# A GpSimd memset ahead of each row gather in `ring`, to pace the indirect DMAs of all three passes

A Trainium2 kernel in raw Bass, reviewed for correctness before it was run.

## The reference

~~~python
import numpy as np
import jax
import jax.numpy as jnp
def _softmax(x, axis=-1):
    return jax.nn.softmax(x, axis=axis)
def _gelu(x):
    return jax.nn.gelu(x, approximate=True)
def _silu(x):
    return jax.nn.silu(x)
def _sigmoid(x):
    return jax.nn.sigmoid(x)
def _layernorm(x, axis=-1, eps=1e-05):
    m = jnp.mean(x, axis=axis, keepdims=True)
    v = jnp.var(x, axis=axis, keepdims=True)
    return (x - m) / jnp.sqrt(v + eps)
def _scatter_add(tgt, idx, src, axis=0):
    return tgt.at[idx].add(src)
def _segment_sum(src, seg, n):
    return jax.ops.segment_sum(src, seg, n)
kernel_name = 'mk_gnn_resnorm_d2_gnn_r8_989f23'
def setup_inputs(seed: int=0):
    np.random.seed(seed)
    _w = jnp.asarray
    def _rec_inputs():
        import jax
        import jax.numpy as jnp
        _gk = jax.random.key(seed)
        x = -0.000202 + 1 * jax.random.normal(jax.random.fold_in(_gk, 1), (12500, 64), jnp.float32)
        src = jax.random.randint(jax.random.fold_in(_gk, 2), (400000,), 0, 12500, jnp.int32)
        dst = jnp.minimum((12500 * jax.random.uniform(jax.random.fold_in(_gk, 3), (400000,)) ** 2.0).astype(jnp.int32), 99999)
        _o = jnp.argsort(dst, stable=True)
        src = src[_o]
        dst = dst[_o]
        edge_attr_64 = -8.16379e-05 + 0.999858 * jax.random.normal(jax.random.fold_in(_gk, 11), (400000, 64), jnp.float32)
        return (x, src, dst, edge_attr_64)
    x, src, dst, edge_attr_64 = _rec_inputs()
    def _L0_gnn_setup():
        import jax, jax.numpy as jnp
        import numpy as np
        N_NODES = 12500
        N_EDGES = 156250
        D_IN = 64
        D_HID = 64
        D_OUT = 64
        def sage_conv(x, src, dst, W_l, b_l, W_r, n_nodes):
            msgs = x[src]
            agg = jax.ops.segment_sum(msgs, dst, num_segments=n_nodes)
            cnt = jax.ops.segment_sum(jnp.ones((src.shape[0],), x.dtype), dst, num_segments=n_nodes)
            mean = agg / jnp.maximum(cnt, 1.0)[:, None]
            return mean @ W_l.T + b_l + x @ W_r.T
        key = jax.random.key(seed)
        k1, k2, k3, k4, k5, k6, k7 = jax.random.split(key, 7)
        x = jax.random.normal(k1, (N_NODES, D_IN), dtype=jnp.float32)
        edge_index = jax.random.randint(k2, (2, N_EDGES), 0, N_NODES, dtype=jnp.int64)
        s1 = 1.0 / np.sqrt(D_IN)
        s2 = 1.0 / np.sqrt(D_HID)
        W1_l = jax.random.uniform(k3, (D_HID, D_IN), jnp.float32, -s1, s1)
        b1_l = jnp.zeros((D_HID,), jnp.float32)
        W1_r = jax.random.uniform(k4, (D_HID, D_IN), jnp.float32, -s1, s1)
        W2_l = jax.random.uniform(k5, (D_OUT, D_HID), jnp.float32, -s2, s2)
        b2_l = jnp.zeros((D_OUT,), jnp.float32)
        W2_r = jax.random.uniform(k6, (D_OUT, D_HID), jnp.float32, -s2, s2)
        return {'x': x, 'edge_index': edge_index, 'W1_l': W1_l, 'b1_l': b1_l, 'W1_r': W1_r, 'W2_l': W2_l, 'b2_l': b2_l, 'W2_r': W2_r}
    _L0_gnn_all = _L0_gnn_setup()
    _L0_gnn_in = {k: v for k, v in _L0_gnn_all.items() if k in ('W1_l', 'b1_l', 'W1_r', 'W2_l', 'b2_l', 'W2_r')}
    del _L0_gnn_all
    def _L1_gnn_setup():
        import jax, jax.numpy as jnp
        import numpy as np
        N = 6250
        EG = 200000
        IN = 64
        OUT = 64
        H = 4
        D = OUT // H
        key = jax.random.key(seed)
        ks = jax.random.split(key, 12)
        s = 1.0 / np.sqrt(IN)
        return {'x': jax.random.normal(ks[0], (N, IN), jnp.float32), 'edge_attr': jax.random.normal(ks[1], (EG, IN), jnp.float32), 'edge_index': jax.random.randint(ks[2], (2, EG), 0, N, jnp.int32), 'Wq': jax.random.uniform(ks[3], (OUT, IN), jnp.float32, -s, s), 'bq': jax.random.uniform(ks[4], (OUT,), jnp.float32, -s, s), 'Wk': jax.random.uniform(ks[5], (OUT, IN), jnp.float32, -s, s), 'bk': jax.random.uniform(ks[6], (OUT,), jnp.float32, -s, s), 'We': jax.random.uniform(ks[7], (OUT, IN), jnp.float32, -s, s), 'be': jax.random.uniform(ks[8], (OUT,), jnp.float32, -s, s), 'Wv': jax.random.uniform(ks[9], (OUT, IN), jnp.float32, -s, s), 'bv': jax.random.uniform(ks[10], (OUT,), jnp.float32, -s, s)}
    _L1_gnn_all = _L1_gnn_setup()
    _L1_gnn_in = {k: v for k, v in _L1_gnn_all.items() if k in ('Wq', 'bq', 'Wk', 'bk', 'We', 'be', 'Wv', 'bv')}
    del _L1_gnn_all
    return {'x': x, 'src': src, 'dst': dst, 'edge_attr_64': edge_attr_64, 'L0_gnn_W1_l': _L0_gnn_in['W1_l'], 'L0_gnn_b1_l': _L0_gnn_in['b1_l'], 'L0_gnn_W1_r': _L0_gnn_in['W1_r'], 'L0_gnn_W2_l': _L0_gnn_in['W2_l'], 'L0_gnn_b2_l': _L0_gnn_in['b2_l'], 'L0_gnn_W2_r': _L0_gnn_in['W2_r'], 'L1_gnn_Wq': _L1_gnn_in['Wq'], 'L1_gnn_bq': _L1_gnn_in['bq'], 'L1_gnn_Wk': _L1_gnn_in['Wk'], 'L1_gnn_bk': _L1_gnn_in['bk'], 'L1_gnn_We': _L1_gnn_in['We'], 'L1_gnn_be': _L1_gnn_in['be'], 'L1_gnn_Wv': _L1_gnn_in['Wv'], 'L1_gnn_bv': _L1_gnn_in['bv']}
def reference(x, src, dst, edge_attr_64, L0_gnn_W1_l, L0_gnn_b1_l, L0_gnn_W1_r, L0_gnn_W2_l, L0_gnn_b2_l, L0_gnn_W2_r, L1_gnn_Wq, L1_gnn_bq, L1_gnn_Wk, L1_gnn_bk, L1_gnn_We, L1_gnn_be, L1_gnn_Wv, L1_gnn_bv):
    import jax
    import jax.numpy as jnp
    def _L0_gnn_ref(x, edge_index, W1_l, b1_l, W1_r, W2_l, b2_l, W2_r):
        import jax, jax.numpy as jnp
        import numpy as np
        N_NODES = 12500
        N_EDGES = 156250
        D_IN = 64
        D_HID = 64
        D_OUT = 64
        def sage_conv(x, src, dst, W_l, b_l, W_r, n_nodes):
            msgs = x[src]
            agg = jax.ops.segment_sum(msgs, dst, num_segments=n_nodes)
            cnt = jax.ops.segment_sum(jnp.ones((src.shape[0],), x.dtype), dst, num_segments=n_nodes)
            mean = agg / jnp.maximum(cnt, 1.0)[:, None]
            return mean @ W_l.T + b_l + x @ W_r.T
        src, dst = (edge_index[0], edge_index[1])
        n = x.shape[0]
        h = sage_conv(x, src, dst, W1_l, b1_l, W1_r, n)
        h = jax.nn.relu(h)
        out = sage_conv(h, src, dst, W2_l, b2_l, W2_r, n)
        return out
    def _L1_gnn_ref(x, edge_attr, edge_index, Wq, bq, Wk, bk, We, be, Wv, bv):
        import jax, jax.numpy as jnp
        import numpy as np
        N = 6250
        EG = 200000
        IN = 64
        OUT = 64
        H = 4
        D = OUT // H
        n = x.shape[0]
        Qh = (x @ Wq.T + bq).reshape(n, H, D)
        Kh = (x @ Wk.T + bk).reshape(n, H, D)
        Vh = (x @ Wv.T + bv).reshape(n, H, D)
        Ee = (edge_attr @ We.T + be).reshape(-1, H, D)
        src = edge_index[0]
        dst = edge_index[1]
        score = (Kh[src] * Qh[dst] * (1.0 / np.sqrt(D)) * Ee).sum(-1)
        score = jnp.exp(jnp.clip(score, -5.0, 5.0))
        msg = Vh[src] * score[..., None]
        wV = jax.ops.segment_sum(msg, dst, num_segments=n)
        return wV.reshape(n, H * D)
    edge_index = jnp.stack([src, dst])
    x = _layernorm(x + _L0_gnn_ref(x, edge_index, L0_gnn_W1_l, L0_gnn_b1_l, L0_gnn_W1_r, L0_gnn_W2_l, L0_gnn_b2_l, L0_gnn_W2_r), axis=-1)
    x = _layernorm(x + _L1_gnn_ref(x, edge_attr_64, edge_index, L1_gnn_Wq, L1_gnn_bq, L1_gnn_Wk, L1_gnn_bk, L1_gnn_We, L1_gnn_be, L1_gnn_Wv, L1_gnn_bv), axis=-1)
    return x
_drawn_inputs = setup_inputs
def setup_inputs(seed=0):
    import zlib
    import numpy as np
    out = dict(_drawn_inputs(seed))
    spreads = {'L0_gnn_b1_l': (0.0, 0.1), 'L0_gnn_b2_l': (0.0, 0.1)}
    factors = {'L1_gnn_bq': 4.152, 'L1_gnn_bk': 3.528, 'L1_gnn_be': 3.456}
    for name, (base, spread) in spreads.items():
        noise = np.random.default_rng([zlib.crc32(name.encode()), seed]).standard_normal(out[name].shape)
        drawn = base * np.exp(spread * noise) if base else spread * noise
        out[name] = jnp.asarray(drawn.astype(out[name].dtype))
    for name, factor in factors.items():
        out[name] = (out[name] * factor).astype(out[name].dtype)
    return out
~~~

## The kernel before

This version passed the check below.

Parts that the change does not touch are left out, as marked.

~~~python
from contextlib import ExitStack
import numpy as np
import concourse.bass as bass
from concourse import mybir
F32 = mybir.dt.float32
BF16 = mybir.dt.bfloat16
F16 = mybir.dt.float16
I32 = mybir.dt.int32
ALU = mybir.AluOpType
ACT = mybir.ActivationFunctionType
AX = mybir.AxisListType.X
ENG = mybir.EngineType
P = 128
D = 64
HEADS = 4
HD = D // HEADS
K = 5
SLOTS = 5
SPLIT = 3
ROW = SPLIT * D
PAIRS = -(-K // 2)
CH = 7
SUBS = 5
EE_A, EE_B = 3, 2
AHEAD = 2
SUM_SLOTS = SLOTS - 1
BEHIND = 2
FREE = SLOTS - 1
W = 10
NUMBERS = 4
PARTS = ((0, 3), (3, 5))
EPS = 1e-5
def program(nc, x, edges, dst, W1l, b1, W1r, W2l, b2, W2r, Wq, bq, Wk, bk, We, be, Wv, bv, edge_attr, out):
    N = x.shape[0]
    E = dst.shape[0]
    NB = -(-N // P)
    FULL = N // P
    REST = N - FULL * P
    GE = P * K
    G = E // GE
    TURNS = G // SLOTS
    BIG = TURNS // SUBS
    RING = SUBS * SLOTS
    CHUNKS = NB // CH
    WIDE = TURNS // 15 * 15
    ZEROED = NB // (BIG - 1)
    GC = TURNS
    GS = G - GC
    SUM_RING = SUBS * SUM_SLOTS
    ROWS = SUBS * W
    HALF = NB // 2
# ... lines 52 to 55 left out
    h_rows = nc.dram_tensor("h_rows", (NB * P, D), F32, kind="Internal").ap()
    kv_rows = nc.dram_tensor("kv_rows", (NB * P, 2 * D), F32, kind="Internal").ap()
    ee_rows = nc.dram_tensor("ee_rows", (G, P, K * D), F32, kind="Internal").ap()
    be_dram = nc.dram_tensor("be_dram", (SPLIT, D), BF16, kind="Internal").ap()
    span_dram = nc.dram_tensor("span_dram", (4, TURNS, SLOTS), I32, kind="Internal").ap()
    with ExitStack() as ctx:
        def sb(name, shape, dt):
            return ctx.enter_context(nc.sbuf_tensor(name, shape, dt))
        def psum(name, shape, dt=F32):
            return ctx.enter_context(nc.psum_tensor(name, shape, dt))
        def sem(name):
            return ctx.enter_context(nc.semaphore(name))
# ... lines 68 to 71 left out
        degree = sb("degree", [P, NB], F32)
        src_ids = sb("src_ids", [P, RING, K], I32)
        dst_ids = sb("dst_ids", [P, (G + AHEAD) * K], I32)
        counted_src = sb("counted_src", [P, GC * K], I32)
        kv = sb("kv", [P, SLOTS, K, 2 * D], F32)
        kv_space = kv[:].rearrange("p u k f -> p (u k f)")
        sum_rows = kv_space[:, 0:(SLOTS + 1) * K * (D + 1)].rearrange("p (u k f) -> p u k f", u=SLOTS + 1, k=K)
        tiles_a, tiles_b = ((end - first) * EE_A for first, end in PARTS)
        sums_space = node_q[:].rearrange("p b f -> p (b f)").bitcast(F32)
        at = EE_A * 2 * PAIRS * D
        attr = sums_space[:, 0:at].rearrange("p (i f) -> p i f", i=EE_A)
        edge_space = sb("edge_space", [P, max(tiles_b, SLOTS) * K * D], F32)
        ee_out = (sums_space[:, at:at + tiles_a * K * D].rearrange("p (i f) -> p i f", i=tiles_a),
                  edge_space[:, 0:tiles_b * K * D].rearrange("p (i f) -> p i f", i=tiles_b))
        at += tiles_a * K * D
        counts = sums_space[:, at:at + NB * ROWS].rearrange("p (b r) -> p b r", b=NB)
        many = sums_space[:, at:at + NB * W]
        many16 = sums_space[:, at + NB * W:at + 3 * NB * W // 2].bitcast(F16)
        assert at + NB * ROWS <= NB * ROW // 2
        ee_in = edge_space[:, 0:SLOTS * K * D].rearrange("p (u k f) -> p u k f", u=SLOTS, k=K)
        hot = sb("hot", [P, SLOTS, K, P], BF16)
        attention_space = sb("attention_space", [P, K * P // 2 + K * D], F32)
        hotT = attention_space[:, 0:K * P // 2].bitcast(BF16).rearrange("p (k n) -> p k n", k=K)
        kqe = attention_space[:, K * P // 2:].rearrange("p (k f) -> p k f", k=K)
        attrT = sb("attrT", [P, PAIRS, P], F32)
        q_block = sb("q_block", [P, ROW], BF16)
        score = sb("score", [P, K * HEADS], F32)
        clipped = sb("clipped", [P, K * HEADS], F32)
        message = sb("message", [P, SLOTS, K, D], F32)
        def as_hots(tile, first):
            return tile[:, first:first + K * P].rearrange("p (k n) -> p k n", k=K)
        early, late = hot[:].rearrange("p u k n -> p (u k n)").bitcast(F32), message[:].rearrange("p u k d -> p (u k d)")
        sum_hot = (as_hots(early, 0), as_hots(early, K * P), as_hots(late, 0), as_hots(late, K * P))
        sum_hot_x = as_hots(kv_space, (SLOTS + 1) * K * (D + 1))
        assert (SLOTS + 1) * K * (D + 1) + K * P <= SLOTS * K * 2 * D
        place_hot = early[:, 2 * K * P:].bitcast(BF16).rearrange("p (k n) -> p k n", k=K)
        between = sb("between", [P, K * NB * W // 2], F32)
        pair_hot = between[:].bitcast(BF16).rearrange("p (k n) -> p k n", k=K)
        row_hots = (as_hots(between, 0), as_hots(between, K * P))
        spare_at = [2 * K * P]
        def spare(count, dt=F32):
            spare_at[0] += count
            assert spare_at[0] <= SLOTS * K * D
            part = late[:, spare_at[0] - count:spare_at[0]]
            return part if dt == F32 else part.bitcast(dt)
        place, pair, offset, beyond = (spare(SUBS * K) for _ in range(4))
        place_i, block_i, ring_src = (spare(SUBS * K, I32) for _ in range(3))
        outside = spare(2 * K).rearrange("p (m k) -> p m k", m=2)
        row_place = spare(3 * SUBS).rearrange("p (m s) -> p m s", m=3)
        row_node = spare(SUBS)
        rows = spare(D + 1)
        at = EE_A * 2 * PAIRS * D + tiles_a * K * D + NB * ROWS
        window = sums_space[:, at:at + 2 * GC].rearrange("p (m g) -> p m g", m=2)
        assert at + 2 * GC <= NB * ROW // 2
        after_h = node_h[:].rearrange("p b f -> p (b f)")
        hot32 = after_h[:, 0:SLOTS * K * P].rearrange("p (u k n) -> p u k n", u=SLOTS, k=K)
        at = SLOTS * K * P
        hot32_x = after_h[:, at:at + K * P].rearrange("p (k n) -> p k n", k=K)
        at += K * P
        hot_x = after_h[:, at:at + K * P // 2].bitcast(BF16).rearrange("p (k n) -> p k n", k=K)
        at += K * P // 2
        hotT_x = after_h[:, at:at + K * P // 2].bitcast(BF16).rearrange("p (k n) -> p k n", k=K)
        at += K * P // 2
        q_block_x = after_h[:, at:at + ROW // 2].bitcast(BF16)
        assert at + ROW // 2 <= NB * D
        squares = after_h[:, NB * D:].rearrange("p (b f) -> p b f", b=NB)
        stage = between[:, 0:CH * 2 * D].rearrange("p (i f) -> p i f", i=CH)
        stageT = between[:, CH * 2 * D:CH * 4 * D].rearrange("p (i f) -> p i f", i=CH)
        mid = between[:, CH * 4 * D:CH * 5 * D].rearrange("p (i f) -> p i f", i=CH)
        assert 2 * D == P and CH * 5 * D <= K * NB * W // 2
        total = sb("total", [P, 2, CH], F32)
        raw_queries = message[:].rearrange("p u k d -> p (u k d)")[:, 0:3 * CH * D].rearrange("p (a i f) -> p a i f", a=3, i=CH)
        assert 3 * CH <= SLOTS * K
        var = sb("var", [P, NB], F32)
        std = sb("std", [P, NB], F32)
        ident = sb("ident", [P, P], F32)
        ident16 = sb("ident16", [P, P], BF16)
        iota = sb("iota", [P, P], BF16)
        base = sb("base", [P, NB], F32)
        assert 10 * D <= CH * 2 * D
        w_in = stage[0:D].rearrange("p i f -> p (i f)")[:, 0:10 * D].rearrange("p (w f) -> p w f", w=10)
        w1 = sb("w1", [P, D], F32)
        w2 = sb("w2", [P, D], F32)
        wkvq = sb("wkvq", [D + 1, 3 * D], F32)
        we2 = sb("we2", [P, 2 * D], F32)
        be_parts = sb("be_parts", [P, 2 * PAIRS, D], BF16)
        be_row = sb("be_row", [1, 2, D], F32)
        be_split = sb("be_split", [1, SPLIT, D], BF16)
        ones16 = sb("ones16", [P, P], BF16)
        unused = sb("unused", [P, 1], F32)
        zero = sb("zero", [P, 1], F32)
        zeros16 = sb("zeros16", [P, K * D], BF16)
        bias = sb("bias", [P, 2, D], F32)
        span = sb("span", [TURNS, 5, SLOTS], I32)
        dst_all = node_h[0:TURNS].rearrange("p b f -> p (b f)").bitcast(I32)[:, 0:SLOTS * GE].rearrange(
            "p (r e) -> p r e", r=SLOTS)
        later = node_h[0:1].rearrange("p b f -> p (b f)")
        srow = later[:, 0:3 * (G + 1)].rearrange("p (m g) -> p m g", m=3)
        at = 3 * (G + 1)
        irow = later[:, at:at + 4 * G].bitcast(I32).rearrange("p (m g) -> p m g", m=4)
        at += 4 * G
        before = later[:, at:at + G + 1].bitcast(I32)
        at += G + 1
        srow_s = later[:, at:at + 3 * (GS + 1)].rearrange("p (m g) -> p m g", m=3)
        at += 3 * (GS + 1)
        before_s = later[:, at:at + GS + 1].bitcast(I32)
        at += GS + 1
        crow = later[:, at:at + 8 * (GC + 1)].rearrange("p (m g) -> p m g", m=8)
        at += 8 * (GC + 1)
        crow_i = later[:, at:at + 2 * GC].bitcast(I32).rearrange("p (m g) -> p m g", m=2)
        at += 2 * GC
        window_row = later[:, at:at + 2 * GC].rearrange("p (m g) -> p m g", m=2)
        assert at + 2 * GC <= NB * 2 * D
        table = sb("table", [1, G + 8], I32)
        tables = attention_space[0:1].bitcast(I32)
        sum_table, counted_table = tables[:, 0:GS + 8], tables[:, GS + 8:GS + 8 + GC]
        assert GS + 8 + GC <= K * P // 2 + K * D
        ps_sum = psum("ps_sum", [P, 512])
        ps_t = psum("ps_t", [P, 1024])
        ps_e = psum("ps_e", [P, 512])
        ps_hot32 = psum("ps_hot32", [P, 512])
        ps_hot = ps_hot32[:].bitcast(BF16)
        ps_q = psum("ps_q", [P, 512])
        ps_kv = psum("ps_kv", [P, 1024])
        ps_query = (ps_q, ps_kv[:, 512:1024], ps_q, ps_kv[:, 512:1024], ps_e)
        ps_main = [bank[:, half * (D + 1):(half + 1) * (D + 1)] for bank in (ps_sum, ps_q) for half in range(2)]
        ps_extra = ps_kv[:, 0:512]
        ps_further = ps_hot32[:, 0:D + 1]
        ps_rows = ps_kv[0:ROWS, 0:D + 1]
        ps_counts = (ps_kv[:, 0:HALF * W], ps_kv[:, 512:512 + HALF * W])
        ps_windows = (ps_kv[:, 0:SUBS * (D + 1)].rearrange("p (s f) -> p s f", s=SUBS),
                      ps_kv[:, 512:512 + SUBS * (D + 1)].rearrange("p (s f) -> p s f", s=SUBS))
        numbers = ps_t[:, 512:1024].bitcast(F16)[:, 0:NB * W]
        sum_columns = numbers[:, 0:P]
        assert W * NB >= P
        columns = ps_t[:, 896:1024]
        weight = ps_t[:, 0:K * HEADS]
        kq = ps_t[:, 64:64 + K * D].rearrange("p (k f) -> p k f", k=K)
        assert CH * P <= 896
        HALVES = ((0, 4), (4, CH))
        kvq_parts = [(0, 2, ps_kv[:, 0:512]), (2, 2, ps_kv[:, 512:1024]), (4, 2, ps_e[:]), (6, 1, ps_hot32[:])]
        assert sum(count for _, count, _ in kvq_parts) == CH
        def halves_of(banks):
            return [(first, end, bank[:, 0:(end - first) * P]) for (first, end), bank in zip(HALVES, banks)]
        one_banks = (halves_of((ps_t[:, 0:512], ps_sum[:])), halves_of((ps_kv[:, 0:512], ps_kv[:, 512:1024])))
        one_products = (ps_q, ps_e)
        turned_rows = (stageT, stage)
        two_banks = (ps_t[:, 0:512], ps_t[:, 512:1024], ps_sum[:])
        two_order = []
        for c in range(-1, CHUNKS + 1):
            two_order += [("normed", c - 1, half) for half in range(2) if 0 <= c - 1]
            two_order += [("rows", c + 1, half) for half in range(2) if c + 1 < CHUNKS]
        def two_use(kind, c, half):
            at = two_order.index((kind, c, half))
            first, end = HALVES[half]
            return at, two_banks[at % 3][:, 0:(end - first) * P]
        x_in = sem("x_in")
        w_landed = sem("w_landed")
        dst_landed = sem("dst_landed")
        consts = sem("consts")
        wT = sem("wT")
        w_ready = sem("w_ready")
        setup = sem("setup")
        span_ready = sem("span_ready")
        span_stored = sem("span_stored")
        span_landed = sem("span_landed")
        table_ready = sem("table_ready")
        idents = sem("idents")
        windows_ready, windows_spread = sem("windows_ready"), sem("windows_spread")
        be_ready, be_stored, be_landed = sem("be_ready"), sem("be_stored"), sem("be_landed")
        ids_in, dst_in = sem("ids_in"), sem("dst_in")
        attr_in = sem("attr_in")
        ee_turned, ee_copied, ee_made, ee_parts = sem("ee_turned"), sem("ee_copied"), sem("ee_made"), sem("ee_parts")
        ee_stored = sem("ee_stored")
        block = ctx.enter_context(nc.Block())
        def hold(engine):
            engine.nop(nofuse=True)
        class Pass:
            def __init__(self, name):
                self.got = [sem(f"{name}_got{u}") for u in range(SLOTS)]
                self.hot = sem(f"{name}_hot")
                self.summed = sem(f"{name}_summed")
                self.step = sem(f"{name}_step")
                self.added = sem(f"{name}_added")
                if name != "att":
# ... lines 257 to 259 left out
                    self.o_got, self.o_hot, self.o_summed, self.o_added, self.o_step = (
                        sem(f"{name}_o_{n}") for n in ("got", "hot", "summed", "added", "step"))
                    self.number = sem(f"{name}_number")
                else:
# ... lines 264 to 336 left out
        def _(sp):
            first_sources = PARTS[0][1] * SUM_SLOTS
            sp.dma_start(src_ids[:, 0:first_sources, :], edges_v[:, GC:GC + first_sources, 0:K]).then_inc(ids_in, 16)
            dst_v = dst.rearrange("(q r e) -> q r e", q=TURNS, r=SLOTS)
            for first, end in ((0, WIDE), (WIDE, TURNS)):
# ... lines 342 to 353 left out
            def load_sources(part, ring, landed, slots, first_group):
                sp.wait_ge(ids_in, 16 * landed)
                first, end = PARTS[part]
                sp.dma_start(src_ids[:, first * slots:end * slots, :],
                             edges_v[:, bass.ds(ring * (SUBS * slots) + (first_group + first * slots), (end - first) * slots), 0:K]).then_inc(ids_in, 16)
            def load_destinations(first, count):
# ... lines 360 to 368 left out
            def feed_sums(p, phase, first_e, per):
                def refill(j, T, ring, rings, following, sources):
                    if following:
                        e = first_e + (T * SUBS + j + 1) * per
                        sp.wait_ge(ee_turned, e)
                        load_attr(e, per)
                    for part, (_, end) in enumerate(PARTS):
                        if j + 1 == end:
                            sp.wait_ge(p.summed, (T * SUBS + end) * SUM_SLOTS + FREE)
                            if sources:
                                load_sources(part, ring, 2 * (phase * BIG + rings) + part, SUM_SLOTS, GC)
                if phase:
                    sp.wait_ge(ee_turned, first_e)
                load_attr(first_e, per)
                with sp.Fori(0, BIG - 2) as T:
                    if not phase:
                        sp.wait_ge(dst_in, T * (16 * 3) + 16 * 6)
                        load_edges(T + 2)
                    for j in range(SUBS):
                        refill(j, T, T + 1, T + 1, True, True)
                if not phase:
                    sp.wait_ge(dst_in, 16 * 3 * BIG)
                    sp.dma_start(dst_ids[:, G * K:].rearrange("p (g k) -> p g k", g=AHEAD), edges_v[:, 0:AHEAD, K:2 * K]).then_inc(dst_in, 16)
                for T in (BIG - 2, BIG - 1):
                    for j in range(SUBS):
                        refill(j, T, (T + 1) % BIG, T + 1, T * SUBS + j + 1 < TURNS, not (phase and T == BIG - 1))
                if phase:
                    for part in range(len(PARTS)):
                        load_sources(part, 0, 2 * (2 * BIG) + part, SLOTS, 0)
            def feed_attention(p):
                sp.wait_ge(ee_stored, 16 * 2 * BIG * len(PARTS) + 16)
                def products(t):
                    for part, (first, end) in enumerate(PARTS):
                        sp.wait_ge(p.message, t * SLOTS + end)
                        sp.dma_start(ee_in[:, first:end].rearrange("p u k f -> p u (k f)"),
                                     ee_v[:, bass.ds(t * SLOTS + first, end - first), :]).then_inc(p.ee[part], 16)
                products(0)
                with sp.Fori(0, BIG - 1) as T:
                    for j in range(SUBS):
                        products(T * SUBS + j + 1)
                        for part, (_, end) in enumerate(PARTS):
                            if j + 1 == end:
                                load_sources(part, T + 1, 2 * (2 * BIG + T + 1) + part, SLOTS, 0)
                with sp.Fori(TURNS - SUBS + 1, TURNS) as t:
                    products(t)
            load_edges(0)
            sp.wait_ge(be_ready, 1)
            sp.dma_start(be_dram.rearrange("s d -> (s d)").rearrange("(o f) -> o f", o=1), be_split[:].rearrange("o s d -> o (s d)")).then_inc(be_stored, 16)
            sp.wait_ge(be_stored, 16)
            for i in range(2 * PAIRS):
                sp.dma_start(be_parts[0:SPLIT, i, :], be_dram).then_inc(be_landed, 16)
            load_sources(1, 0, 1, SUM_SLOTS, GC)
            sp.wait_ge(dst_in, 16 * 3)
            load_edges(1)
            feed_sums(sum_x, 0, 0, EE_A)
            store_rows(d_one, h_rows_v, node_h[:, :, D:2 * D], 1)
            feed_sums(sum_h, 1, EE_A * TURNS, EE_B)
            store_rows(d_kvq, kv_rows_v, node_h, len(kvq_parts))
            feed_attention(att)
            with sp.Fori(0, CHUNKS - 1) as c:
                sp.wait_ge(d_end.normed, c + 1)
                sp.dma_start(out_full[:, bass.ds(c * CH, CH), :], node_x[:, bass.ds(c * CH, CH), D:2 * D]).then_inc(d_end.stored, 16)
            sp.wait_ge(d_end.normed, CHUNKS)
            sp.dma_start(out_full[:, (CHUNKS - 1) * CH:FULL, :], node_x[:, (CHUNKS - 1) * CH:FULL, D:2 * D]).then_inc(d_end.stored, 16)
            sp.dma_start(out[FULL * P:N, :], node_x[0:REST, FULL, D:2 * D]).then_inc(d_end.stored, 16)
            sp.wait_ge(d_end.stored, 16 * (CHUNKS + 1))
        @block.gpsimd
        def _(pool):
            nc.gpsimd.memset(ident[:], 0.0).then_inc(idents, 1)
            pool.wait_ge(idents, 1)
            nc.gpsimd.affine_select(out=ident[:], in_=ident[:], compare_op=ALU.not_equal, fill=1.0, base=0,
                                    pattern=[[-1, P]], channel_multiplier=1).then_inc(idents, 1)
            nc.gpsimd.iota(iota[:], pattern=[[1, P]], base=0, channel_multiplier=0,
                           allow_small_or_imprecise_dtypes=True).then_inc(idents, 1)
            nc.gpsimd.iota(base[:], pattern=[[P, NB]], base=0, channel_multiplier=0,
                           allow_small_or_imprecise_dtypes=True).then_inc(idents, 1)
            nc.gpsimd.iota(row_place[:, 0, :], pattern=[[-W, SUBS]], base=0, channel_multiplier=1,
                           allow_small_or_imprecise_dtypes=True).then_inc(idents, 1)
            nc.gpsimd.iota(many, pattern=[[1, NB * W]], base=0, channel_multiplier=0,
                           allow_small_or_imprecise_dtypes=True).then_inc(idents, 1)
            def gather(p, through, phase, table_rows, into, width):
                def row_gather(into_slot, ids, got):
                    nc.gpsimd.indirect_dma_start(
                        out=into_slot, out_offset=None, in_=table_rows, in_offset=bass.IndirectOffsetOnAxis(ap=ids, axis=0),
                    ).then_inc(got, 16)
                def beyond_windows(T, j):
                    skipped, _, _, some = counted_words(ENG.Pool, T * SUBS + j, 1)[0]
                    with pool.If(some):
                        pool.wait_ge(p.number, T * NUMBERS + NUMBERS)
                        pool.wait_ge(p.o_added, skipped * NB + 1)
                        hold(pool)
                        for k in range(K):
                            row_gather(into[:, SLOTS, k, 0:width], ring_src[:, j * K + k:j * K + k + 1], p.o_got)
                def ring(T, first_slots_free, slots):
                    for j in range(SUBS):
                        for part, (first, _) in enumerate(PARTS):
                            if j == first:
                                pool.wait_ge(ids_in, T * (16 * len(PARTS)) + 16 * (phase * BIG * len(PARTS) + part + 1))
                        for u in range(slots):
                            at = j * slots + u
                            if not (first_slots_free and at < SLOTS):
                                pool.wait_ge(through, T * (SUBS * slots) + at + 1)
                                hold(pool)
                            if phase < 2 and at in beyond_at:
                                if first_slots_free and at == min(beyond_at):
                                    pool.wait_ge(table_ready, 1)
                                beyond_windows(T, beyond_at[at])
                            for k in range(K):
                                row_gather(into[:, at % SLOTS, k, 0:width], src_ids[:, at, k:k + 1], p.got[at % SLOTS])
                if phase == 2:
                    with pool.Fori(0, BIG) as T:
                        ring(T, False, SLOTS)
                elif phase:
                    with pool.Fori(0, BIG) as T:
                        ring(T, False, SUM_SLOTS)
                else:
                    ring(0, True, SUM_SLOTS)
                    with pool.Fori(1, BIG) as T:
                        ring(T, False, SUM_SLOTS)
            def scale(c, d):
                pool.wait_ge(d.rooted, c + 1)
                z = node_x[:, c * CH:(c + 1) * CH, D:2 * D]
                nc.gpsimd.tensor_tensor(z, z, over_features(std[:, c * CH:(c + 1) * CH]), ALU.mult).then_inc(d.normed, 1)
            def split_queries(c):
                raw, rest = raw_queries[:, c % 2], raw_queries[:, 2]
                into = node_q[:, c * CH:(c + 1) * CH, :]
                pool.wait_ge(d_kvq.read, c + 1)
                nc.gpsimd.tensor_copy(into[:, :, 0:D], raw).then_inc(split_step, 1)
                pool.wait_ge(split_step, 3 * c + 1)
                nc.gpsimd.tensor_tensor(rest, raw, into[:, :, 0:D], ALU.subtract).then_inc(split_step, 1)
                pool.wait_ge(split_step, 3 * c + 2)
                nc.gpsimd.tensor_copy(into[:, :, D:2 * D], rest).then_inc(split_step, 1)
                pool.wait_ge(split_step, 3 * c + 3)
                nc.gpsimd.tensor_tensor(into[:, :, 2 * D:], rest, into[:, :, D:2 * D], ALU.subtract).then_inc(split_done, 1)
                pool.wait_ge(split_done, c + 1)
            gather(sum_x, sum_x.summed, 0, x, sum_rows, D)
            pool.wait_ge(d_one.stored, 16 * CHUNKS)
            gather(sum_h, sum_h.summed, 1, h_rows, sum_rows, D)
            for c in range(CHUNKS):
                scale(c, d_two)
                if c > 0:
                    split_queries(c - 1)
            split_queries(CHUNKS - 1)
            pool.wait_ge(d_kvq.stored, 16 * CHUNKS)
            gather(att, att.message, 2, kv_rows, kv, 2 * D)
            for c in range(CHUNKS):
                scale(c, d_end)
        @block.tensor
        def _(pe):
            pe.wait_ge(idents, 2)
            pe.wait_ge(w_landed, 16 * 15)
            nc.tensor.transpose(ps_t[:, 0:D], w_in[:, 0:2, :].rearrange("p a b -> p (a b)"), ident[0:D, 0:D])
            nc.tensor.transpose(ps_t[:, D:2 * D], w_in[:, 2:4, :].rearrange("p a b -> p (a b)"), ident[0:D, 0:D])
            nc.tensor.transpose(ps_t[:, 2 * D:3 * D], w_in[:, 7:9, :].rearrange("p a b -> p (a b)"), ident[0:D, 0:D])
            for i in range(3):
                last = nc.tensor.transpose(ps_t[0:D, 512 + i * D:512 + (i + 1) * D], w_in[:, 4 + i, :], ident[0:D, 0:D])
            last.then_inc(wT, 1)
            pe.wait_ge(w_ready, 1)
            pe.wait_ge(windows_ready, 1)
            nc.tensor.matmul(ps_e[:, 0:2 * GC], srow[:, 0, 0:P], window_row.rearrange("p m g -> p (m g)"), start=True, stop=True).then_inc(windows_spread, 1)
            def sum_group(to, one_hots, u, done):
                for k in range(K):
                    mm = nc.tensor.matmul(to[:, 0:D + 1], one_hots[:, k, :], sum_rows[:, u, k, :],
                                          start=(k == 0), stop=(k == K - 1))
                mm.then_inc(done, 1)
            def turn_attr(i, e, landed):
                pe.wait_ge(attr_in, landed)
                pe.wait_ge(ee_copied, e + 1)
                for pair in range(PAIRS):
                    tp = nc.tensor.transpose(ps_t[:, pair * P:(pair + 1) * P], attr[:, i, pair * P:(pair + 1) * P], ident[:])
                tp.then_inc(ee_turned, 1)
            def edge_products(e):
                pe.wait_ge(ee_copied, e + 2)
                nc.tensor.matmul(ps_e[:, 0:PAIRS * P], ones16[:], be_parts[:].rearrange("p i d -> p (i d)"), start=True, stop=False)
                for pair in range(PAIRS):
                    mm = nc.tensor.matmul(ps_e[:, pair * P:(pair + 1) * P], attrT[:, pair, :], we2[:],
                                          start=False, stop=(pair == PAIRS - 1))
                mm.then_inc(ee_made, 1)
            def sum_pairs(p, phase, first_e, per, nodes, width, rows_there, there):
                assert per < SUM_SLOTS
                def count_tile(T, s, k):
                    i = T * (SUBS * K) + (s * K + k)
                    if k == 0:
                        pe.wait_ge(p.copied, T * SUBS + s + 1)
                    pe.wait_ge(p.pair_hot, i + 1)
                    for half, bank in enumerate(ps_counts):
                        mm = nc.tensor.matmul(bank, place_hot[:, k, :], pair_hot[:, k, half * HALF * W:(half + 1) * HALF * W],
                                              start=(k == 0), stop=(k == K - 1))
                    mm.then_inc(p.counted, 1)
                def count_rows(T, first, end):
                    if first == 0:
                        pe.wait_ge(p.copied, T * SUBS + SUBS + 1)
                        pe.wait_ge(rows_there, there)
                    for b in range(first, end):
                        mm = nc.tensor.matmul(ps_rows[:, 0:width], counts[:, b, :], nodes[:, b, D:D + width],
                                              start=(b == 0), stop=(b == NB - 1))
                    if end == NB:
                        mm.then_inc(p.rows, 1)
                def sum_windows(T):
                    pe.wait_ge(p.row_hot, T + 1)
                    for to, one_hots in zip(ps_windows, row_hots):
                        for s in range(SUBS):
                            mm = nc.tensor.matmul(to[:, s, 0:width], one_hots[0:ROWS, s, :], rows[0:ROWS, 0:width], start=True, stop=True)
                    mm.then_inc(p.row_summed, 1)
                def sum_beyond(T, s):
# ... lines 574 to 583 left out
                with pe.Fori(0, BIG) as T:
                    for j in range(SUBS):
                        t = T * SUBS + j
                        words = sum_words(ENG.PE, t, 0, SUM_SLOTS)
                        for u in range(SUM_SLOTS):
                            at = j * SUM_SLOTS + u
                            before, first, more = words[u]
                            g = t * SUM_SLOTS + u
                            pe.wait_ge(p.got[at % SLOTS], (T * (SUM_RING // SLOTS) + at // SLOTS) * (16 * K) + 16 * K)
                            pe.wait_ge(p.hot, g + (1 if at % 2 else 2))
                            hold(pe)
# ... lines 595 to 746 left out
        def _(act):
# ... lines 748 to 754 left out
            act.wait_ge(table_ready, 1)
            def copy_turned(bank, into, first, end):
                return nc.scalar.copy(into[:, first:end, :], bank.rearrange("p (i j) -> p i j", i=end - first))
            def layer_one(d):
                for c in range(CHUNKS):
                    for half, (first, end, bank) in enumerate(one_banks[c % 2]):
                        act.wait_ge(d.turned, 2 * c + half + 1)
                        copy_turned(bank, turned_rows[c % 2], first, end).then_inc(d.copied, 1)
            def square(c, d, into):
                act.wait_ge(d.centred, c + 1)
                nc.scalar.activation(into, node_x[:, c * CH:(c + 1) * CH, D:2 * D], ACT.Square).then_inc(d.squared, 1)
            def root(c, d):
                act.wait_ge(d.var, c + 1)
# ... lines 768 to 795 left out
            def edge_tiles(p, first_e, per, parts_before):
# ... lines 797 to 803 left out
                def copy_tile(e):
                    act.wait_ge(ee_turned, e + 1)
                    act.wait_ge(ee_made, e + 1)
                    nc.scalar.copy(attrT[:], ps_t[:, 0:PAIRS * P].rearrange("p (i j) -> p i j", i=PAIRS)).then_inc(ee_copied, 1)
                def copy_products(e, into):
                    act.wait_ge(ee_made, e + 2)
                    hold(act)
                    return nc.scalar.copy(into, ps_e[:, 0:K * D].rearrange("p (o f) -> p o f", o=1))
                with act.Fori(0, BIG) as T:
                    for part, (first, end) in enumerate(PARTS):
# ... lines 814 to 879 left out
        def _(dve):
# ... lines 881 to 974 left out
            def attention_table():
# ... lines 976 to 979 left out
                v.tensor_tensor(table[:, 1:G + 1], before[:, 0:G], irow[:, 1, :], ALU.bitwise_or)
            def one_hot(g, b, into, ready):
                v.scalar_tensor_tensor(into, dst_ids[:, bass.ds(g * K, K)].rearrange("p (k o) -> p k o", o=1).to_broadcast([P, K, P]),
                                       base[:, bass.ds(b, 1)], columns.rearrange("p (o n) -> p o n", o=1).to_broadcast([P, K, P]),
                                       ALU.subtract, ALU.is_equal).then_inc(ready, 1)
            def add_rows(b, sums, nodes, count_edges):
                if count_edges:
                    v.tensor_tensor(degree[:, bass.ds(b, 1)], degree[:, bass.ds(b, 1)], sums[:, D:D + 1], ALU.add)
                return v.tensor_tensor(nodes[:, bass.ds(b, 1), 0:D], nodes[:, bass.ds(b, 1), 0:D],
                                       sums[:, 0:D].rearrange("p (o f) -> p o f", o=1), ALU.add)
            def sum_one_hots(g, b, into, ready):
                v.scalar_tensor_tensor(into, dst_ids[:, bass.ds((g + GC) * K, K)].rearrange("p (k o) -> p k o", o=1).to_broadcast([P, K, P]),
                                       base[:, bass.ds(b, 1)], sum_columns.rearrange("p (o n) -> p o n", o=1).to_broadcast([P, K, P]),
                                       ALU.subtract, ALU.is_equal).then_inc(ready, 1)
# ... lines 994 to 1031 left out
            def add_windows(p, T, words, last_words, nodes, count_edges):
                width = D + 1 if count_edges else D
                dve.wait_ge(p.rows, T + 2)
                v.tensor_copy(rows[0:ROWS, 0:width], ps_rows[:, 0:width])
                for i, one_hots in enumerate(row_hots):
                    made = v.scalar_tensor_tensor(one_hots[0:ROWS], row_node[0:ROWS].rearrange("p (k o) -> p k o", o=1).to_broadcast([ROWS, SUBS, P]),
# ... lines 1038 to 1212 left out
            with dve.Fori(0, TURNS) as t:
                words = group_words(ENG.DVE, t, 1, SLOTS + 3)
                for u in range(SLOTS):
                    g = t * SLOTS + u
                    s = Steps(p.step, g * 2)
                    dve.wait_ge(p.got[u], t * (16 * K) + 16 * K)
                    hold(dve)
                    for part, (first, _) in enumerate(PARTS):
# ... lines 1221 to 1251 left out
def kernel(**inputs):
    import concourse.bacc as bacc
    from concourse.bass_utils import run_bass_kernel_spmd as run
    E = inputs["src"].shape[0]
# ... lines 1256 to 1263 left out
    for n, a in arrays.items():
        a = np.ascontiguousarray(a)
        feeds[f"in_{n}"] = a
        args.append(nc.dram_tensor(f"in_{n}", a.shape, mybir.dt.from_np(a.dtype), kind="ExternalInput").ap())
    shape = tuple(np.asarray(inputs["x"]).shape)
    args.append(nc.dram_tensor("out_0", shape, F32, kind="ExternalOutput").ap())
# ... lines 1270 to 1273 left out
~~~

## The change

The change spaces out the indirect row gathers that the Pool queue issues in the two neighbour sums and the attention pass. Before each gather in `ring`, GpSimd clears a small scratch tile, `pause`, so that consecutive descriptor generations are separated by a short, fixed piece of Pool work. The scratch holds no data, so the results should stay the same. Gathers in the conditional `beyond_windows` path keep their direct form.

~~~diff
--- before.py
+++ after.py
@@ -158,8 +158,9 @@
         be_row = sb("be_row", [1, 2, D], F32)
         be_split = sb("be_split", [1, SPLIT, D], BF16)
         ones16 = sb("ones16", [P, P], BF16)
         unused = sb("unused", [P, 1], F32)
+        pause = sb("pause", [P, 128], F32)
         zero = sb("zero", [P, 1], F32)
         zeros16 = sb("zeros16", [P, K * D], BF16)
         bias = sb("bias", [P, 2, D], F32)
         span = sb("span", [TURNS, 5, SLOTS], I32)
@@ -450,8 +451,11 @@
                 def row_gather(into_slot, ids, got):
                     nc.gpsimd.indirect_dma_start(
                         out=into_slot, out_offset=None, in_=table_rows, in_offset=bass.IndirectOffsetOnAxis(ap=ids, axis=0),
                     ).then_inc(got, 16)
+                def paced_gather(*what):
+                    nc.gpsimd.memset(pause[:], 0.0)
+                    row_gather(*what)
                 def beyond_windows(T, j):
                     skipped, _, _, some = counted_words(ENG.Pool, T * SUBS + j, 1)[0]
                     with pool.If(some):
                         pool.wait_ge(p.number, T * NUMBERS + NUMBERS)
@@ -473,9 +477,9 @@
                                 if first_slots_free and at == min(beyond_at):
                                     pool.wait_ge(table_ready, 1)
                                 beyond_windows(T, beyond_at[at])
                             for k in range(K):
-                                row_gather(into[:, at % SLOTS, k, 0:width], src_ids[:, at, k:k + 1], p.got[at % SLOTS])
+                                paced_gather(into[:, at % SLOTS, k, 0:width], src_ids[:, at, k:k + 1], p.got[at % SLOTS])
                 if phase == 2:
                     with pool.Fori(0, BIG) as T:
                         ring(T, False, SLOTS)
                 elif phase:
~~~

## The check

The check is the build for the chip, then a run in the instruction-level simulator with its race detector on. The run must end, and the outputs must be finite and agree with the reference within bounds. The ways it can end:

A. it passes
B. a data race: two accesses to the same memory (SBUF, PSUM or DRAM) that nothing orders, a PSUM bank conflict among them
C. a semaphore race: a wait that different increments can meet, or an increment or clear that is not ordered with a wait and can change what the wait sees
D. deadlock or hang: instructions wait on each other for ever, whether the build finds the cycle, the simulator stops, or the run times out
E. NaN or inf turns up in an output or on the way
F. wrong values: finite, but they differ from the reference by more than the check allows
G. a read of memory that was never written or still holds another tile's data, or an access out of bounds
H. the build refuses the kernel: no space, an operand or instruction that the hardware rules do not allow, or a check of the builder such as low-precision accumulation
I. the chip stops the program with an error

## The review, before the run

The change adds one SBUF tensor, `pause = sb("pause", [P, 128], F32)`, and one Pool instruction, `nc.gpsimd.memset(pause[:], 0.0)`, before each of the K = 5 gathers of a slot. No semaphore is added, moved or removed.

**Space.** The kernel is packed tightly, so the total matters. With N = 12500 and E = 400000, NB is 98, G is 625 and TURNS is 125.
- `node_x`, `node_h` and `node_q` are declared in omitted lines. Their uses imply about 50568 (row width 2D+1, for the ones column), 50176 and 37632 bytes per partition.
- The next largest are `kv` 12800, `dst_ids` 12540, `between` 9800, `edge_space` 7680, and `hot` and `message` at 6400 each.
- With each tensor rounded to 32 bytes, the visible list and these three come to about 212128 bytes.
- The Trainium skill's SBUF page gives about 208 KiB usable on trn2, which is 212992 bytes. Adding 512 gives about 212640, so it fits with little left.
- One further omitted line beside the node tensors could hold another allocation, so this is close but not proven.

**Write after write on `pause`.** This place deserves the least trust. There are 25·20·5 = 2500 memsets in each sum pass and 25·25·5 = 3125 in the attention pass. All write the same bytes, and none has a `then_inc` or a wait on its predecessor.
- Only Pool touches `pause`, and nothing reads it, so there is no read after write and no cross-engine pair.
- The skill's GPSIMD page says that core k serves partitions 16k to 16k+15 of each instruction. Two memsets therefore meet only inside one core, in order, with the same value.
- The existing code already relies on in-order completion within an engine. `sum_group` increments only on its last matmul, and `add_rows` returns only its second write after updating `degree`.
- Pool code that reads its own output does wait, for example `pool.wait_ge(idents, 1)` before `affine_select`. That is a true read after write and does not apply here.
- A detector that demands a semaphore even for same-engine rewrites would still report a race.

**Waits ahead of the gathers.** In steady state, `pool.wait_ge(through, ...)` is followed by `hold(pool)`, a nop that is not fused. The wait therefore completes before the memset and the gather that follow.
- The exception is the first ring of phase 0, where `at < SLOTS` skips the hold. There the `ids_in` wait may now attach to the memset instead of the gather.
- Pool runs one ordered stream, so the gather still comes after the wait. The read of `src_ids` stays behind the load.

**Counts.** `paced_gather` passes its arguments to `row_gather` unchanged, with the same `.then_inc(got, 16)`.
- Each slot use still adds 5·16 = 80 to its `p.got[at % SLOTS]`. PE and DVE wait for multiples of `16 * K` = 80.
- `ids_in`, `through`, `number` and `o_got` keep their counts.

**Deadlock.** The memset waits on nothing and no engine waits on it, so the wait graph is unchanged. About 8125 short instructions do not threaten the run time.

**Buffer reuse.** `sum_rows` and `kv` slots are still guarded by `through`. A later gather start can only widen those margins. `pause` aliases no other view, unlike the regions carved out of `node_h`, `between` or `message`.

**Operands.** A float32 SBUF memset over 128 partitions and 128 columns is an ordinary GpSimd operation and touches no PSUM. Later tensors shift by 512 bytes, which preserves alignment.

**Values.** The gathered rows, one-hots, sums and attention arithmetic are untouched. No uninitialised byte becomes readable, because `pause` is never an input.

**Closures.** `row_gather` is defined before `paced_gather` in the same `gather` scope, and the starred arguments match its three parameters.

What remains is the detector's treatment of same-engine rewrites and the narrow SBUF margin. The first is backed by the existing reliance on in-order completion, and the second by the arithmetic.

Chances: A 0.70, B 0.14, C 0.01, D 0.02, E 0.01, F 0.02, G 0.01, H 0.08, I 0.01.

Forecast: A

## The result

The version failed with a data race.

~~~text
RaceCondition: Single-core race (core 0)
WRITE(pause) without proper synchronization with prior op WRITE(pause) which is Pool instruction #12, but this WRITE is only synchronized with Pool instructions through #5.
Prior Instruction I-665 :  PL Memset wait:S[ids_in]>=16 out=[dt.float32@pause_set:[[128, 128], [1, 128]]] mode=Const constant=0 
Current Instruction I-669 :  PL Memset out=[dt.float32@pause_set:[[128, 128], [1, 128]]] mode=Const constant=0 
~~~

## The repair

A later version passed the same check. Against the failing version:

~~~diff
--- before.py
+++ after.py
@@ -153,19 +153,18 @@
         w1 = sb("w1", [P, D], F32)
         w2 = sb("w2", [P, D], F32)
         wkvq = sb("wkvq", [D + 1, 3 * D], F32)
         we2 = sb("we2", [P, 2 * D], F32)
         be_parts = sb("be_parts", [P, 2 * PAIRS, D], BF16)
         be_row = sb("be_row", [1, 2, D], F32)
         be_split = sb("be_split", [1, SPLIT, D], BF16)
         ones16 = sb("ones16", [P, P], BF16)
         unused = sb("unused", [P, 1], F32)
-        pause = sb("pause", [P, 128], F32)
         zero = sb("zero", [P, 1], F32)
         zeros16 = sb("zeros16", [P, K * D], BF16)
         bias = sb("bias", [P, 2, D], F32)
         span = sb("span", [TURNS, 5, SLOTS], I32)
         dst_all = node_h[0:TURNS].rearrange("p b f -> p (b f)").bitcast(I32)[:, 0:SLOTS * GE].rearrange(
             "p (r e) -> p r e", r=SLOTS)
         later = node_h[0:1].rearrange("p b f -> p (b f)")
         srow = later[:, 0:3 * (G + 1)].rearrange("p (m g) -> p m g", m=3)
         at = 3 * (G + 1)
@@ -447,19 +446,19 @@
                            allow_small_or_imprecise_dtypes=True).then_inc(idents, 1)
             nc.gpsimd.iota(many, pattern=[[1, NB * W]], base=0, channel_multiplier=0,
                            allow_small_or_imprecise_dtypes=True).then_inc(idents, 1)
             def gather(p, through, phase, table_rows, into, width):
                 def row_gather(into_slot, ids, got):
                     nc.gpsimd.indirect_dma_start(
                         out=into_slot, out_offset=None, in_=table_rows, in_offset=bass.IndirectOffsetOnAxis(ap=ids, axis=0),
                     ).then_inc(got, 16)
                 def paced_gather(*what):
-                    nc.gpsimd.memset(pause[:], 0.0)
+                    pool.drain()
                     row_gather(*what)
                 def beyond_windows(T, j):
                     skipped, _, _, some = counted_words(ENG.Pool, T * SUBS + j, 1)[0]
                     with pool.If(some):
                         pool.wait_ge(p.number, T * NUMBERS + NUMBERS)
                         pool.wait_ge(p.o_added, skipped * NB + 1)
                         hold(pool)
                         for k in range(K):
                             row_gather(into[:, SLOTS, k, 0:width], ring_src[:, j * K + k:j * K + k + 1], p.o_got)
~~~

## Which parts matter

Each of these was run through the same check:

- only the part of the repair at lines 456 to 456 (from `nc.gpsimd.memset(pause[:], 0.0)`) of the failing version: passed the check

## Why

The fault is the line `nc.gpsimd.memset(pause[:], 0.0)` in `paced_gather`. Every call writes the same whole tile, `[[128, 128], [1, 128]]`. No call carries a `then_inc`, and between the two reported writes no semaphore reports that the earlier one has completed.

**How the message comes about, in code order:**

1. Pool sets up `ident`, `iota`, `base`, `row_place` and `many`. Its only wait on its own work there is `pool.wait_ge(idents, 1)`, which covers the first memset of `ident`.
2. `gather(sum_x, sum_x.summed, 0, x, sum_rows, D)` enters `ring(0, True, SUM_SLOTS)`. At `j = 0`, part 0, the `ids_in` wait has the value 0 · 32 + 16 · (0 + 0 + 1) = 16.
3. Slots with `at < SLOTS` skip both `pool.wait_ge(through, ...)` and `hold(pool)`. The wait therefore rides on the next Pool instruction, the memset for `u = 0`, `k = 0`. The tool prints it as I-665 with `wait:S[ids_in]>=16`, Pool instruction #12.
4. The row gather follows. Its `.then_inc(got, 16)` reports the DMA's completion, and Pool does not wait for it here.
5. A later memset writes `pause` again. It is I-669 and prints with no wait. By code order the next memset is the one for `k = 1`, and the small gap in instruction numbers fits, but the message does not name the trip.

Between steps 3 and 5 nothing tells Pool that instruction #12 has finished. The detector knows Pool's own completions only "through #5". 12 is greater than 5, so the two writes count as unordered. That #5 is the `ident` memset agrees with the single self-wait, but the numbering scheme is not shown.

Equal values and the absence of a reader do not help, because the report is write against write on the same bytes. The same unguarded memset stands before each of the 8125 paced gathers; the message names one pair, and whether later pairs, with the `through` waits between some of them, would be reported is not shown.

**The repair.** Line 456 replaces the memset with `pool.drain()`. That line alone passed the check, so it is sufficient. It cures the reported race by removing the conflicting accesses: a drain writes no tile, so nothing about `pause` is left to order. It also makes Pool wait for its engine to go idle before each gather. That is a different kind of spacing from a fixed 128-element write.

Deleting `pause = sb("pause", [P, 128], F32)` is tidying. It frees 512 bytes per partition and has no part in the cure.

**Not settled.** A semaphore on each memset with a wait before the next should also satisfy the detector (not run). So might keeping the memset behind a drain (not run; how the detector treats a drain is not shown). Whether the drain paces the gathers as the memset would have is not shown.

## On a chip

Probably no harm: both writes store 0.0, nothing reads `pause`, and the Trainium skill's GPSIMD page gives each Q7 core its own 16 partitions, each core going on to the next instruction only after finishing its own share. That rests on the page and the code; no chip run is shown, so here it is mainly the checker that objects.

## The review in hindsight

The review picked the right place, named the right pair of writes and said that a strict detector "would still report a race". It then gave B 0.14 and forecast a pass.

The step that failed is resting the Pool rewrite on "The existing code already relies on in-order completion within an engine." Its two examples are `sum_group` on TensorE and `add_rows` on VectorE. Neither is a Pool rewrite. The matmuls of `sum_group` do write one PSUM region K times with no wait between them, but as one accumulation on TensorE, and `add_rows` writes two different tensors.

The printed Pool code points the other way. `split_queries` reuses the scratch `raw_queries[:, 2]` on every chunk. It ends with `pool.wait_ge(split_done, c + 1)`, which makes Pool wait for itself before the next chunk overwrites that scratch.

The review also set aside `pool.wait_ge(idents, 1)` as "a true read after write". `affine_select` there has `out=ident[:]`, so the same wait also orders a second write. Reasoning about cores and equal values describes the hardware, while the check asks for a recorded ordering.

The prediction that the `ids_in` wait might attach to the memset was right, as the tool text shows. No semaphore count was at fault.

## What to carry to other kernels

When a change adds a dummy instruction for timing, treat its scratch output as a real buffer and ask what orders each write after the previous one, even on one engine and with the same value. In hand-synchronised code, look at how the same engine's existing lines reuse scratch: a wait on its own semaphore there is a sign that program order is not being relied on. If only a pause is needed, an instruction that touches no memory, such as the drain here, avoids the question. "Harmless on the hardware" does not close a suspicion when the check includes a race detector.
